# A change to a kernel

A Trainium2 kernel in raw Bass. Each change is traced through the code before it is run; then its result is given, and at the end why.

## The inputs

The reference program's inputs, by name, type and shape:

~~~text
x: float32 [6250, 256]
src: int32 [100000]
dst: int32 [100000]
edge_weight: float32 [100000]
L0_gnn_W0: float32 [256, 256]
L0_gnn_b0: float32 [256]
L0_gnn_g0: float32 [256]
L0_gnn_beta0: float32 [256]
L0_gnn_W1: float32 [256, 256]
L0_gnn_b1: float32 [256]
L0_gnn_g1: float32 [256]
L0_gnn_beta1: float32 [256]
L0_ffn_Wr: float32 [256, 8]
L0_ffn_br: float32 [8]
L0_ffn_ln_g: float32 [8, 256]
L0_ffn_ln_b: float32 [8, 256]
L0_ffn_W1: float32 [8, 256, 1024]
L0_ffn_b1: float32 [8, 1024]
L0_ffn_W2: float32 [8, 1024, 256]
L0_ffn_b2: float32 [8, 256]
L1_gnn_W_self: float32 [256, 256]
L1_gnn_b_self: float32 [256]
L1_gnn_W_msg: float32 [256, 256]
L1_gnn_b_msg: float32 [256]
L1_gnn_ln_gamma: float32 [256]
L1_gnn_ln_beta: float32 [256]
L1_ffn_attention_mask: float32 [8, 1, 1, 512]
L1_ffn_wr: float32 [256, 1]
L1_ffn_br: float32 [1]
L1_ffn_w1: float32 [256, 1024]
L1_ffn_b1: float32 [1024]
L1_ffn_w2: float32 [1024, 256]
L1_ffn_b2: float32 [256]
~~~

## The kernel

This version passes the check below. Parts that the changes do not touch are left out, as marked.

~~~python
from contextlib import ExitStack
import numpy as np
import concourse.bass as bass
from concourse import mybir
ALU = mybir.AluOpType
ACT = mybir.ActivationFunctionType
AX = mybir.AxisListType.X
F32 = mybir.dt.float32
BF16 = mybir.dt.bfloat16
F16 = mybir.dt.float16
U16 = mybir.dt.uint16
I32 = mybir.dt.int32
P = 128
# ... lines 14 to 24 left out
PAIR = 2
# ... lines 26 to 29 left out
HALF, QUARTERS = 4, 4
CH = EC
PLAN = HALF * QUARTERS
SPLIT = 8
GC = CH // SPLIT
LAYERS = SPLIT // 2
SEGS = SPLIT * NT
BIG = CH // PAIR
PIECES = -(-(BIG + SEGS) // PLAN) * PLAN
COLUMNS = PAIR * PIECES
AHEAD = 2 * HALF * PAIR
REACH = GC // PAIR + NT
MID = EC // 2
# ... lines 43 to 58 left out
BATCH = 7
BATCHES = GC // BATCH
assert CH % SU == 0 and EU == 2 * PAIR and HALF * PAIR < EU * LAG and LAG < GROUPS and GC % PAIR == 0 and CH * P >= E and CH < 1 << 10 and 2 * PIECES < 1 << 13
assert SPLIT * GC == CH and MID % GC == 0 and GC <= P and BATCHES * BATCH == GC and BATCHES % 2 == 0 and LAST < P
# ... lines 63 to 65 left out
class Chain:
    def __init__(self, eng, sem):
        self.eng, self.sem, self.n, self.base = eng, sem, 0, 0
    def done(self, ins):
        ins.then_inc(self.sem, 1)
        self.n += 1
    def settle(self, but=0):
        self.eng.wait_ge(self.sem, self.base + self.n - but)
    def link(self, ins):
        self.done(ins)
# ... lines 76 to 81 left out
def gate(eng, sem, value, passed):
    eng.wait_ge(sem, value)
# ... lines 84 to 88 left out
class Program:
    def __init__(self, nc, ctx):
        self.nc, self.ctx, self.names, self.stage = nc, ctx, 0, ""
    def sb(self, name, shape, dt=F32, ctx=None):
        return (ctx or self.ctx).enter_context(self.nc.sbuf_tensor(self.stage + name, shape, dt))
    def ps(self, name, shape, ctx):
        return ctx.enter_context(self.nc.psum_tensor(self.stage + name, shape, F32))
    def sem(self, name, ctx):
        return self.nc.alloc_semaphore(self.stage + name)
def sort_edges_and_normalize(p, io, dram):
    nc = p.nc
    with ExitStack() as ctx:
# ... lines 101 to 106 left out
        ones_row = p.plan[:, 0:GC // 2].bitcast(F16)
# ... lines 108 to 111 left out
        before = p.sb("before16", [P, P], F16, ctx)
        before_twice = p.plan[0:NT, GC:GC + TWICE].bitcast(F32)
# ... lines 114 to 129 left out
        hot = lambda ap: ap.rearrange("p (c m) -> p c m", c=BATCH)
        in_ranks = ranks[:].rearrange("p k c -> p (k c)")
        in_mask = mask[:].rearrange("p u c -> p (u c)").bitcast(F32)
        lane_hot = [hot(in_ranks[:, slot * BATCH * P:(slot + 1) * BATCH * P]) for slot in range(SLOTS - 1)]
        lane_hot.append(hot(in_mask[:, 0:BATCH * P]))
        col_hot, values = ([hot(take(BATCH * GC)) for slot in range(SLOTS)] for k in range(2))
        edge_lane, edge_col = [take(EC), p.rec1[:, 0, :]], [take(EC), p.rec1[:, 1, :]]
        edge_rec = [p.edge_row[:].bitcast(F32), p.edge_weight[:, EC:2 * EC]]
        placed = [p.ps(f"placed{k}", [P, 2, 512], ctx) for k in range(2)]
        counted = p.ps("counted", [P, 2, 512], ctx)
        small = p.ps("small", [P, 512], ctx)
        psw = [p.ps("psw", [P, 512], ctx), counted[:, 1, :]]
        s = lambda name: p.sem(name, ctx)
# ... lines 143 to 155 left out
        group_out = [placed[0][:, h, 0:GC] for h in range(2)]
        PER = 2 * BATCHES
        def columns_at(i, h, b):
            return bass.ds(2 * GC * i + GC * h + BATCH * b, BATCH)
        def wide(ap, width):
            return ap.unsqueeze(2).to_broadcast([P, BATCH, width])
        AHEAD = 2
        @block.gpsimd
        def _(pool):
# ... lines 165 to 168 left out
            c.done(nc.gpsimd.iota(p.iota[:], [[1, P]], base=0, channel_multiplier=0,
# ... lines 170 to 177 left out
            nc.gpsimd.iota(p.chunk_no[:], [[1, PIECES]], base=0, channel_multiplier=0,
                           allow_small_or_imprecise_dtypes=True).then_inc(s_const, 1)
            nc.gpsimd.iota(p.part_no[:], [[0, 1]], base=0, channel_multiplier=1,
                           allow_small_or_imprecise_dtypes=True).then_inc(s_const, 1)
            nc.gpsimd.iota(p.node_no[:], [[P, NT]], base=0, channel_multiplier=1,
                           allow_small_or_imprecise_dtypes=True).then_inc(s_const, 1)
        @block.scalar
        def _(act):
# ... lines 186 to 194 left out
            def whole(i, h):
                act.wait_ge(s_placed, SLOTS + PER * i + BATCHES * (h + 1))
                nc.scalar.activation(p.edge_local[:, bass.ds(2 * GC * i + GC * h, GC)], group_out[h],
                                     ACT.Copy).then_inc(s_whole, 1)
            def weigh(i, h, b):
# ... lines 200 to 202 left out
                for j in range(BATCH):
                    at = bass.ds(2 * GC * i + GC * h + BATCH * b + j, 1)
# ... lines 205 to 213 left out
        def _(sp):
            def load(out, source, sem):
                for a, b in ((0, EVEN), (EVEN, EROWS)):
                    sp.dma_start(out[a:b, :], source[a * EC:b * EC].rearrange("(p c) -> p c", c=EC)).then_inc(sem, 16)
                sp.dma_start(out[EROWS:EROWS + 1, 0:ETAIL],
                             source[EROWS * EC:E].rearrange("(a c) -> a c", a=1)).then_inc(sem, 16)
# ... lines 220 to 248 left out
        def _(pe):
            def place():
                with pe.Fori(0, LAYERS) as i:
                    for h in range(2):
                        pe.wait_ge(s_whole, 2 * i + h + 1)
                        for b in range(BATCHES):
# ... lines 255 to 257 left out
                            for j in range(BATCH):
                                mm = nc.tensor.matmul(group_out[h], lane_hot[slot][:, j, :], values[slot][:, j, :],
                                                      start=(b == 0 and j == 0),
                                                      stop=(b == BATCHES - 1 and j == BATCH - 1))
                            mm.then_inc(s_placed, 1)
            def count(k):
                for t in range(NT):
                    pe.wait_ge(s_mask, NT * k + t + 1)
                    for half in range(2):
                        mm = nc.tensor.matmul(counted[0:TWICE, half, 0:MID], strip[:, NT - 1 - t:NT - 1 - t + TWICE],
                                              mask[:, t % U, half * MID:(half + 1) * MID],
# ... lines 269 to 273 left out
            def rank(k):
                pe.wait_ge(s_base, k + 1)
                for t in range(NT):
# ... lines 277 to 280 left out
                    for half in range(2):
                        cols, out = slice(half * MID, (half + 1) * MID), slots[turns[t % U]][:, half, :]
                        nc.tensor.matmul(out, before[:], mask[:, t % U, cols], start=True, stop=False)
                        mm = nc.tensor.matmul(out, chosen[:, t:t + 1].to_broadcast([TWICE, P]), base[0:TWICE, cols],
# ... lines 285 to 305 left out
        def _(dve):
            c = Chain(dve, s_dve)
            M = TWICE
            def count(k):
                with dve.Fori(0, STEPS) as i:
                    for u in range(U):
                        t = U * i + u
                        dve.wait_ge(s_counted, NT * k + t + 1)
                        nc.vector.tensor_scalar(mask[:, u, :], win[:], p.iota[:, bass.ds(t, 1)], None,
                                                ALU.is_equal).then_inc(s_mask, 1)
                dve.wait_ge(s_counted, U + NT * (k + 1))
                by_group = lambda ap: ap[0:M, :].rearrange("p (g c) -> p g c", g=SPLIT)
                for g in range(SPLIT):
                    half, at = divmod(g * GC, MID)
                    c.done(nc.vector.tensor_tensor_scan(running[0:M, g * GC:(g + 1) * GC], ones_row[0:M, :],
                                                        counted[0:M, half, at:at + GC], 0.0, ALU.mult, ALU.add))
                c.settle()
                nc.vector.tensor_copy(full[0:M, :], by_group(running)[:, :, GC - 1]).then_inc(s_full, 1)
# ... lines 324 to 329 left out
                for h, rows_of in enumerate((slice(0, 64), slice(64, M))):
                    bounds = p.bounds[rows_of, k, :, :]
                    of = lambda ap: ap[rows_of, 0:SPLIT].rearrange("p (b h) -> p b h", h=2)[:, :, h]
                    c.link(nc.vector.tensor_scalar(bounds[:, :, 0], p.chunk_no[rows_of, 0:LAYERS], float(2 * GC * P),
                                                   float(h * GC * P), ALU.mult, ALU.add))
# ... lines 335 to 337 left out
                c.link(nc.vector.tensor_tensor(by_group(base_i), by_group(running),
                                               start[0:M, :].unsqueeze(2).to_broadcast([M, SPLIT, GC]), ALU.add))
# ... lines 340 to 344 left out
            def rank(k):
                def make(t, u):
                    nc.vector.tensor_scalar(mask[:, u, :], win[:], p.iota[:, bass.ds(t, 1)], None,
                                            ALU.is_equal).then_inc(s_again, 1)
# ... lines 349 to 376 left out
            def place():
                with dve.Fori(0, LAYERS) as i:
                    for h in range(2):
                        for b in range(BATCHES):
                            slot, n, at = (BATCHES * h + b) % SLOTS, PER * i + BATCHES * h + b, columns_at(i, h, b)
                            dve.wait_ge(s_placed, n + 1)
                            nc.vector.tensor_tensor(col_hot[slot], p.chunk_no[:, 0:GC].unsqueeze(1).to_broadcast([P, BATCH, GC]),
                                                    wide(edge_col[0][:, at], GC), ALU.is_equal).then_inc(s_col, 1)
                            nc.vector.tensor_tensor(lane_hot[slot], p.iota[:].unsqueeze(1).to_broadcast([P, BATCH, P]),
                                                    wide(edge_lane[0][:, at], P), ALU.is_equal).then_inc(s_lane, 1)
# ... lines 387 to 423 left out
            with dve.Fori(0, STEPS) as i:
                for u in range(U):
                    norm.take(flat(xb[:, bass.ds(U * i + u, 1), :]), U * i + u).then_inc(s_dve, 1)
# ... lines 427 to 431 left out
class RowNorm:
    def __init__(self, p, ctx, room=None):
        self.p = p
        tag = f"n{p.names}"
        p.names += 1
        sizes = {"stats": [P, NT, 6], "mean": [P, NT], "half": [P, NT], "var": [P, NT], "rstd": [P, NT], "shift": [P, NT]}
        self.stats, self.mean, self.half, self.var, self.rstd, self.shift = room.rooms if room else (
            p.sb(tag + name, size, F32, ctx) for name, size in sizes.items())
        self.rooms = (self.stats, self.mean, self.half, self.var, self.rstd, self.shift)
        self.s_var = p.sem(tag + "s_var", ctx)
        self.s_std = p.sem(tag + "s_std", ctx)
        self.s_shift, self.s_by_dve, self.s_by_act = (p.sem(tag + x, ctx) for x in ("s_shift", "s_by_dve", "s_by_act"))
    def take(self, row, t):
        return self.p.nc.vector.bn_stats(self.stats[:, bass.ds(t, 1), :].rearrange("p a s -> p (a s)"), row)
    def finish(self, dve, c, part=0, t=slice(0, NT), shift=False):
        v, st = self.p.nc.vector, self.stats[:, t, :]
        mean, half, var, rstd = (x[:, t] for x in (self.mean, self.half, self.var, self.rstd))
        c.done(v.tensor_tensor(mean, st[:, :, 1], st[:, :, 4], ALU.add))
        c.done(v.tensor_tensor(half, st[:, :, 1], st[:, :, 4], ALU.subtract))
# ... lines 451 to 453 left out
        c.done(v.tensor_tensor(half, half, half, ALU.mult))
        c.done(v.tensor_scalar(var, var, 4.0 / D, None, ALU.mult))
        c.settle()
        c.link(v.tensor_tensor(var, var, half, ALU.add))
# ... lines 458 to 469 left out
    def apply(self, dve, buf, out):
# ... lines 471 to 473 left out
        with dve.Fori(0, STEPS) as i:
            for u in range(self.BY_DVE):
                t = bass.ds(U * i + u, 1)
                v.tensor_scalar(flat(out[:, t, :]), flat(buf[:, t, 0:D]), self.mean[:, t], self.rstd[:, t],
                                ALU.subtract, ALU.mult).then_inc(self.s_by_dve, 1)
    def apply_rest(self, act, buf, out):
        act.wait_ge(self.s_shift, 1)
        with act.Fori(0, STEPS) as i:
            for u in range(self.BY_DVE, U):
                t = bass.ds(U * i + u, 1)
# ... lines 484 to 492 left out
def send_steps(sp, made, dram, buf, sem):
    with sp.Fori(0, STEPS) as i:
        for counted, per in made:
            sp.wait_ge(counted, per * i + per)
        sp.dma_start(dram[bass.ds(P * U * i, P * U), :].rearrange("(t p) d -> p t d", p=P),
                     buf[:, bass.ds(U * i, U), 0:D]).then_inc(sem, 16)
class Binning:
    def __init__(self, p, ctx, bins, chunks):
        self.p, self.bins, self.chunks = p, bins, chunks
        tag = f"b{p.names}"
        p.names += 1
        self.count = p.sb(tag + "count", [P, bins], F32, ctx)
        self.start = p.sb(tag + "start", [P, bins], F32, ctx)
        self.total = p.sb(tag + "total", [P, 2 * bins + 2], F32, ctx)
        self.total_i = p.sb(tag + "total_i", [P, bins + 1], I32, ctx)
        self.full = p.sb(tag + "full", [P, bins + 1], F32, ctx)
        self.cum = p.sb(tag + "cum", [P, bins], F32, ctx)
        self.onesb = p.sb(tag + "onesb", [P, bins], F32, ctx)
        self.ended = p.sb(tag + "ended", [P, chunks], F32, ctx)
        self.ps = p.ps(tag + "ps", [P, 512], ctx)
        self.psrow = p.ps(tag + "psrow", [P, 1024], ctx)
        self.s_count = p.sem(tag + "s_count", ctx)
        self.s_sums = p.sem(tag + "s_sums", ctx)
        self.s_whole = p.sem(tag + "s_whole", ctx)
        self.s_cum = p.sem(tag + "s_cum", ctx)
        self.s_ended = p.sem(tag + "s_ended", ctx)
        self.s_row = p.sem(tag + "s_row", ctx)
    def products(self, pe, k, count, s_count):
        p, nc, B = self.p, self.p.nc, self.bins
        pe.wait_ge(s_count, k + 1)
        nc.tensor.matmul(self.ps[:, 0:B], p.before[:], self.count[:], start=True, stop=True)
        nc.tensor.matmul(self.ps[:, 64:64 + B], p.ones[:], self.count[:], start=True, stop=True)
        nc.tensor.matmul(self.ps[0:B, 128:129], self.count[:], p.ones[:, 0:1], start=True, stop=True).then_inc(self.s_sums, 1)
        pe.wait_ge(self.s_whole, k + 1)
        nc.tensor.matmul(self.ps[0:B, 192:193], p.upto[0:B, 0:B], self.full[0:B, B:B + 1],
# ... lines 528 to 534 left out
    def starts(self, dve, c, k, shift, chunk):
# ... lines 536 to 540 left out
        c.done(nc.vector.tensor_copy(self.start[:], self.ps[:, 0:B]))
        c.done(nc.vector.tensor_scalar(self.total[:, 0:B], self.ps[:, 64:64 + B], float(chunk - 1), None, ALU.add))
        c.done(nc.vector.tensor_scalar(self.total[0:B, B:B + 1], self.ps[0:B, 128:129], float(chunk - 1), None, ALU.add))
# ... lines 544 to 551 left out
        c.link(nc.vector.tensor_scalar(self.cum[:], self.cum[:], float(chunk), -1.0, ALU.mult, ALU.add))
        c.link(nc.vector.tensor_tensor(self.start[:], self.start[:], self.cum[:], ALU.add))
    def table(self, dve, c, k, row):
        p, nc, B, M = self.p, self.p.nc, self.bins, self.chunks
        dve.wait_ge(self.s_cum, k + 1)
        c.link(nc.vector.tensor_copy(self.total[0:B, B + 1:B + 2], self.ps[0:B, 192:193]))
        nc.vector.tensor_scalar(self.ended[0:B, :], p.chunk_no[0:B, 0:M], self.total[0:B, B + 1:B + 2], None,
                                ALU.is_ge).then_inc(self.s_ended, 1)
        dve.wait_ge(self.s_row, k + 1)
        c.link(nc.vector.tensor_scalar(row[0:1, 0:M], self.psrow[0:1, 0:M], float(B - 1), None, ALU.min))
def at_least_one(eng, value, most):
    register = eng.alloc_register()
    eng.reg_alu(register, value, 1, ALU.max)
    return eng.snap(register, min_val=1, max_val=most)
HOSTED = LAYERS * 2 * BATCHES
HOT_SLOTS = 3
BEHIND = 2
def place_turns():
    col = [m * 23 // 14 for m in range(HOSTED)]
# ... lines 571 to 578 stand in the diff
        parts = [room[:, a:z] for a, z in zip(starts, starts[1:])]
        self.tiles_used = -(-starts[-1] // D)
        assert self.tiles_used <= NT - 1
        hot = lambda ap: ap.rearrange("p (c m) -> p c m", c=BATCH)
        self.lane_hot = [hot(ap) for ap in parts[0:HOT_SLOTS]]
        self.col_hot = [hot(ap) for ap in parts[HOT_SLOTS:HOT_SLOTS + 2]]
        self.values = [ap.rearrange("p (c f m) -> p c f m", c=BATCH, f=2) for ap in parts[HOT_SLOTS + 2:]]
        self.out = [p.ps(f"hosted{k}", [P, 512], ctx)[:, 0:2 * GC] for k in range(2)]
        self.lane, self.col = p.rec1[:, 0, :], p.rec1[:, 1, :]
        self.fields = [p.edge_weight[:, EC:2 * EC], p.edge_weight[:, 0:EC]]
        self.s_lane, self.s_col, self.s_scaled, self.s_placed, self.s_whole, self.s_back = (
            p.sem("h_" + x, ctx) for x in ("s_lane", "s_col", "s_scaled", "s_placed", "s_whole", "s_back"))
    def make_columns(self, dve, m):
# ... lines 592 to 604 stand in the diff
        if b == 0 and group >= 2:
            pe.wait_ge(self.s_whole, group - 1)
        pe.wait_ge(self.s_lane, m + 1)
        pe.wait_ge(self.s_scaled, m + 1)
        for j in range(BATCH):
            mm = self.p.nc.tensor.matmul(self.out[group % 2], self.lane_hot[m % HOT_SLOTS][:, j, :],
                                         self.values[m % HOT_SLOTS][:, j, :, :].rearrange("p f m -> p (f m)"),
                                         start=(b == 0 and j == 0), stop=(b == BATCHES - 1 and j == BATCH - 1))
        mm.then_inc(self.s_placed, 1)
    def act(self, act, h1):
        p, nc = self.p, self.p.nc
        def weigh(m):
            act.wait_ge(self.s_col, m + 1)
            if m >= HOT_SLOTS:
                act.wait_ge(self.s_placed, m - HOT_SLOTS + 1)
            for j in range(BATCH):
                for f, field in enumerate(self.fields):
                    last = nc.scalar.activation(self.values[m % HOT_SLOTS][:, j, f, :], self.col_hot[m % 2][:, j, :], ACT.Copy,
                                                scale=field[:, BATCH * m + j:BATCH * m + j + 1])
            last.then_inc(self.s_scaled, 1)
        def whole(group):
            act.wait_ge(self.s_placed, BATCHES * (group + 1))
            nc.scalar.activation(p.rec1[:, :, GC * group:GC * (group + 1)],
                                 self.out[group % 2].rearrange("p (f c) -> p f c", f=2), ACT.Copy).then_inc(self.s_whole, 1)
        LATE = 1
        for m in range(HOSTED):
            weigh(m)
            if m >= BATCHES and m % BATCHES == LATE:
                whole(m // BATCHES - 1)
        whole(SPLIT - 1)
        act.wait_ge(self.s_placed, HOSTED)
        act.dma_start(p.xb[:, 0:self.tiles_used, :], tiles(h1, 0, self.tiles_used)).then_inc(self.s_back, 16)
        act.wait_ge(self.s_back, 16)
def sum_over_edges(p, source, order, weighted, fresh, own=None, centre=(), hosts=False):
    nc, v = p.nc, p.nc.vector
    with ExitStack() as ctx:
        counts_too = fresh and not weighted
        cols = D + 1 if counts_too else D
        fields = 2 if weighted else 1
        got = p.sb("got", [P, SU, cols], F32, ctx)
# ... lines 645 to 651 stand in the diff
                    for half in range(2)]
# ... lines 653 to 659 stand in the diff
        s_ready, s_built, s_onehot, s_sum = s("s_ready"), s("s_built"), s("s_onehot"), s("s_sum")
        s_landed, s_free = s("s_landed"), s("s_free")
        if centre:
            middle = p.sb("middle", [P, len(centre)], F32, ctx)
            s_totals, s_middle, s_centred = s("s_totals"), s("s_middle"), s("s_centred")
        if own is not None:
            own_rhs, own_biases = own
            own_row, own_flip, own_bias = p.moe_b2[:, 0:2, :], p.moe_b2[:, 2:4, :], p.moe_b2[0:1, 4, :]
            ps_flip = [p.ps(f"own_ps_flip{q}", [P, 512], ctx) for q in range(2)]
            ps_own = [p.ps(f"own_ps{q}", [P, 512], ctx) for q in range(2)]
            banks = banks + ps_flip + ps_own
            s_put, s_flip, s_copied, s_own, s_taken, s_kept = (
                s("own_" + x) for x in ("s_put", "s_flip", "s_copied", "s_own", "s_taken", "s_kept"))
        plan = p.plan[0:1, 0:PIECES // PLAN * (PLAN + QUARTERS)].rearrange("a (g v) -> a g v", v=PLAN + QUARTERS)
        freed = p.plan[0:1, PIECES // PLAN * (PLAN + QUARTERS):]
        if fresh:
            room = p.acc[:].rearrange("p t d -> p (t d)")
            at = 0
            M = TWICE
# ... lines 679 to 682 left out
            dense = [take(CH), p.rec1[:, 1, :]][0:fields]
# ... lines 684 to 687 left out
            dense_flip = [take(SPLIT * P, GC) for k in range(fields)]
            chunk, above, below = (take(PIECES) for k in range(3))
            pick, inside = [take(PIECES, GC) for r in range(PAIR)], [take(PIECES) for r in range(PAIR)]
# ... lines 691 to 701 left out
            cell, cell_i = p.sb("cell", [P, 6 * LAYERS + 1 + 2 * PAIR], F32, ctx), p.sb("cell_i", [P, 2 * LAYERS], I32, ctx)
            minus, halved = ([cell[:, 6 * LAYERS + 1 + PAIR * n + r:6 * LAYERS + 2 + PAIR * n + r] for r in range(PAIR)]
# ... lines 704 to 710 left out
            def wide(n):
                return [banks[2 * n + h][:, 0:z - a] for h, (a, z) in enumerate(parts)]
            def by_column(table):
                return table[:, 0:COLUMNS].rearrange("p (n r) -> p n r", r=PAIR)
            count_row = banks[7][0:1, 0:CH // EU]
# ... lines 716 to 718 left out
        def over_steps(eng, step):
            if hosted:
                for i in range(STEPE):
                    step(i, None)
            elif own is None:
# ... lines 724 to 731 left out
        def _(sp):
            if fresh:
                sp.wait_ge(s_plan, 3)
            def step(i):
                _, used = nc.values_load_multi_w_load_instructions(
                    freed[:, bass.ds(GROUPS * i, GROUPS)], (mybir.EngineType.SP,), min_val=0, max_val=PIECES // HALF,
                    skip_runtime_bounds_check_because="the table counts groups of four pieces, from one up")
                for h in range(GROUPS):
                    if not (isinstance(i, int) and h < LAG):
                        sp.wait_ge(s_sum, at_least_one(sp, used[h], PIECES // HALF))
# ... lines 742 to 747 left out
        def _(act):
            if fresh:
                for k in range(fields):
                    act.wait_ge(s_turned, k + 1)
                    for n in range(2):
                        nc.scalar.activation(dense_flip[k][:, 512 * n:512 * (n + 1)], banks[2 * k + n][0:GC, :],
                                             ACT.Copy).then_inc(s_kept_flip, 1)
                def clear(a, b):
                    nc.scalar.activation(room[:, a:b], p.eps[:].to_broadcast([P, b - a]), ACT.Copy,
# ... lines 757 to 773 left out
            def step(t, q):
                rows_of = flat(p.xb[:, bass.ds(t, 1), :])
# ... lines 776 to 783 left out
            if hosted:
                hosted.act(act, source)
        @block.gpsimd
        def _(pool):
            if counts_too:
# ... lines 789 to 791 left out
            for g in range(CH // EU):
                if g >= GROUPS:
                    pool.wait_ge(s_free, g - GROUPS + 1)
                for c in range(EU * g, EU * (g + 1)):
                    pool.indirect_dma_start(got[:, c % SU, 0:D], None, source,
                                            bass.IndirectOffsetOnAxis(ap=p.edge_row[:, c:c + 1], axis=0)
                                            ).then_inc(s_got[g % GROUPS], 16)
        @block.tensor
        def _(pe):
            if fresh:
                def turn(k):
                    for g in range(SPLIT):
                        last = nc.tensor.transpose(banks[2 * k + g // 4][0:GC, g % 4 * P:(g % 4 + 1) * P],
                                                   dense[k][:, g * GC:(g + 1) * GC], p.ident[:])
                    last.then_inc(s_turned, 1)
                pe.wait_ge(s_dense, 1)
                for k in range(fields):
                    turn(k)
                pe.wait_ge(s_layer, 1)
                pe.wait_ge(s_kept_flip, 2 * fields)
                for bank in banks[0:6]:
# ... lines 813 to 827 left out
                pe.wait_ge(s_pick, PAIR * SPLIT)
                for g, (first, end) in enumerate(reach):
                    for k in range(fields):
                        for r in range(PAIR):
                            for out, (a, z) in zip(wide(PAIR * k + r), parts):
# ... lines 833 to 840 left out
            def step(i, q):
                turn = flat(plan[:, bass.ds(i, 1), :])
                _, where = nc.values_load_multi_w_load_instructions(
                    turn[:, 0:PLAN], (mybir.EngineType.PE,), min_val=0, max_val=SU // PAIR - 1,
                    skip_runtime_bounds_check_because="the plan holds remainders by SU // PAIR")
# ... lines 846 to 848 left out
                for k in range(QUARTERS):
                    pe.wait_ge(s_landed, at_least_one(pe, need[k], CH // EU))
                    pe.wait_ge(s_onehot, QUARTERS * i + k + 1)
                    pe.wait_ge(s_added[HALF - 1], QUARTERS * i + k + 1)
                    for j in range(HALF):
                        pair = got_pairs[:, bass.ds(where[k * HALF + j], 1), :, :].rearrange("p a r d -> p (a r) d")
                        for r in range(PAIR):
                            mm = nc.tensor.matmul(sums[k % 2][j], onehot[:, ((k % 2) * HALF + j) * PAIR + r, :],
                                                  pair[:, r, :], start=(r == 0), stop=(r == PAIR - 1))
                    mm.then_inc(s_sum, 1)
                    if hosted:
                        for m, turn_of in enumerate(place_turns()[2]):
                            if turn_of == QUARTERS * i + k:
                                hosted.place(pe, m)
# ... lines 863 to 877 left out
        def _(dve):
            def unpack(c):
                whole = p.rec1[:, 0, :] if weighted else p.edge_local[:, 0:CH]
# ... lines 881 to 885 left out
            def segments(c):
# ... lines 887 to 890 left out
                number = p.chunk_no[0:M, :]
# ... lines 892 to 896 left out
                for r in range(PAIR):
                    c.done(v.tensor_scalar(minus[r], p.part_no[:], -1.0, -float(P * r), ALU.mult, ALU.add))
                    c.done(v.tensor_scalar(halved[r], p.part_no[:], -float(r), 1.0 / PAIR, ALU.add, ALU.mult))
# ... lines 900 to 904 left out
                c.done(v.scalar_tensor_tensor(out=at_start, in0=number[:, 0:L], scalar=float(2 * NT), in1=whole[:, :, 0],
                                              op0=ALU.mult, op1=ALU.add))
                c.done(v.scalar_tensor_tensor(out=at_end, in0=number[:, 0:L], scalar=float(2 * NT), in1=whole[:, :, 1],
                                              op0=ALU.mult, op1=ALU.add))
                for b in range(L):
                    c.done(v.tensor_scalar(groups[b], number[:, 0:CH // EU], float(EU // PAIR), float(EU // PAIR - 1), ALU.mult, ALU.add))
# ... lines 911 to 917 left out
                for b in range(L):
                    if b >= 2:
                        dve.wait_ge(s_low, b - 1)
                    v.tensor_scalar(ended[b % 2], number, at_end[:, b:b + 1], None, ALU.is_ge).then_inc(s_ended, 1)
                    if b >= 2:
                        dve.wait_ge(s_high, b - 1)
                    v.tensor_scalar(started[b % 2], number, at_start[:, b:b + 1], None, ALU.is_ge).then_inc(s_started, 1)
            def tiles_of_pieces(c):
                tile = p.tile_of[0][0:1, 0:PIECES]
                dve.wait_ge(s_tiles, LAYERS)
                for source, (a, b) in zip(wide(0), parts):
                    c.done(v.tensor_tensor(chunk[:, a:b], p.chunk_no[:, a:b], source, ALU.subtract))
                    c.done(v.tensor_scalar(tile[:, a:b], source[0:1, :], float(SEGS - 1), None, ALU.min))
                c.done(v.memset(freed[:, 0:LAG], 1))
                c.done(v.tensor_scalar(freed[:, LAG:], p.chunk_no[0:1, 0:CH // EU - LAG], float(EU // PAIR),
                                       float(EU // PAIR - 1), ALU.mult, ALU.add))
# ... lines 934 to 937 left out
                for out, n in ((above, 1), (below, 2)):
                    for source, (a, b) in zip(wide(n), parts):
                        c.done(v.scalar_tensor_tensor(out=out[:, a:b], in0=chunk[:, a:b], scalar=float(PAIR * P), in1=source,
                                                      op0=ALU.mult, op1=ALU.subtract))
                c.settle()
                for g, (first, end) in enumerate(reach):
                    for r in range(PAIR):
                        v.tensor_scalar(pick[r][:, first:end], chunk[0:GC, first:end], -float(GC // PAIR * g),
                                        halved[r][0:GC, :], ALU.add, ALU.is_equal).then_inc(s_pick, 1)
# ... lines 947 to 949 left out
                dve.wait_ge(s_pick, PAIR * SPLIT)
# ... lines 951 to 954 left out
            def plans(c):
                numbers = chunk[0:1, :]
                c.done(v.tensor_single_scalar(freed[:, LAG:], freed[:, LAG:], 2, ALU.arith_shift_right))
                c.link(v.tensor_scalar(row_i, numbers, float((1 << 16) * PAIR // SU + 1), None, ALU.mult))
                v.tensor_scalar(freed[:, LAG:], freed[:, LAG:], 1.0, None, ALU.add).then_inc(s_plan, 1)
                c.link(v.tensor_single_scalar(row_i, row_i, 16, ALU.arith_shift_right))
                v.scalar_tensor_tensor(out=plan[:, :, 0:PLAN], in0=row_i.rearrange("a (g v) -> a g v", v=PLAN),
                                       scalar=-float(SU // PAIR), in1=numbers.rearrange("a (g v) -> a g v", v=PLAN),
                                       op0=ALU.mult, op1=ALU.add).then_inc(s_plan, 1)
                dve.wait_ge(s_plan, 2)
                last = numbers.rearrange("a (g q j) -> a g q j", q=QUARTERS, j=HALF)[:, :, :, HALF - 1]
                quarter = row_i[:, 0:PIECES // HALF].rearrange("a (g q) -> a g q", q=QUARTERS)
# ... lines 967 to 969 left out
                for r in range(PAIR):
                    c.done(v.tensor_scalar(inside[r], above, minus[r], None, ALU.is_ge))
                c.settle()
                for r in range(PAIR):
# ... lines 974 to 977 left out
                for r in range(PAIR):
                    for n, (a, b) in enumerate(parts):
                        c.done(v.scalar_tensor_tensor(out=by_column(p.edge_local)[:, a:b, r], in0=wide(r)[n], scalar=1.0,
                                                      in1=inside[r][:, a:b], op0=ALU.add, op1=ALU.mult))
                        if weighted:
                            c.done(v.tensor_copy(by_column(p.edge_weight)[:, a:b, r], wide(PAIR + r)[n]))
                c.done(v.memset(p.edge_local[:, COLUMNS:], 0.0))
                if weighted:
                    c.done(v.memset(p.edge_weight[:, COLUMNS:], 0.0))
                c.settle()
                v.tensor_scalar(p.edge_local[:], p.edge_local[:], 1.0, None, ALU.subtract).then_inc(s_placed, 1)
                dve.wait_ge(s_placed, 1)
            TURN = HALF * PAIR
            def build(half, c, built):
                out = onehot[:, half * TURN:(half + 1) * TURN, :]
                if weighted:
                    v.tensor_copy(now[:, half, 0, :], p.edge_local[:, bass.ds(c, TURN)]).then_inc(s_built, 1)
                    v.tensor_copy(now[:, half, 1, :], p.edge_weight[:, bass.ds(c, TURN)]).then_inc(s_built, 1)
                    dve.wait_ge(s_built, 2 * built)
# ... lines 997 to 1006 stand in the diff
            elif counts_too:
                v.memset(got[:, :, D:D + 1], 1.0).then_inc(s_ready, 1)
            if fresh:
                c = Chain(dve, s_dve)
                unpack(c)
# ... lines 1012 to 1017 stand in the diff
            if not fresh:
                v.memset(p.acc[:], 0.0).then_inc(s_added[HALF - 1], 1)
            else:
                v.memset(spare[:, 2:4], 0.0).then_inc(s_added[HALF - 1], 1)
                dve.wait_ge(s_zeroed, 4)
            def step(g):
                _, tile_regs = nc.values_load_multi_w_load_instructions(
                    p.tile_of[0][0:1, bass.ds(PLAN * g, PLAN)], (mybir.EngineType.DVE,),
                    min_val=0, max_val=NT - 1,
                    skip_runtime_bounds_check_because="the table counts the tiles that ended, and is cut at NT - 1")
                for k in range(QUARTERS):
                    turn = QUARTERS * g + k + 1
                    if not hosted:
                        turn = dve.snap(turn)
                    dve.wait_ge(s_sum, turn)
                    for j in range(HALF):
                        if j == 0:
                            dve.wait_ge(s_added[HALF - 1], turn + 1)
                        else:
                            dve.wait_ge(s_added[j - 1], turn)
                        a = p.acc[:, bass.ds(tile_regs[k * HALF + j], 1), 0:cols].rearrange("p a d -> p (a d)")
                        v.tensor_tensor(a, a, sums[k % 2][j], ALU.add).then_inc(s_added[j], 1)
                    build(k % 2, PAIR * PLAN * g + (k + 2) * TURN, turn + 2)
                    if hosted:
                        for n, make in enumerate((hosted.make_columns, hosted.make_lanes)):
# ... lines 1043 to 1045 left out
            if hosted:
# ... lines 1047 to 1052 left out
class Project:
    def __init__(self, p, ctx, rhs, cols, put, take, then):
        self.p, self.rhs, self.cols, self.put, self.take, self.then = p, rhs, cols, put, take, then
        n = len(rhs)
        self.slots = p.sb("pr_rows", [P, U, n, D], F32, ctx)
        self.flip = p.sb("pr_flip", [P, U, n * D], F32, ctx)
        self.spare = p.sb("pr_spare", [P, 6], F32, ctx)
        self.ps_flip = [p.ps(f"pr_psflip{i}", [P, 512], ctx) for i in range(4)]
        self.ps_out = [p.ps(f"pr_psout{i}", [P, 512], ctx) for i in range(4)]
        self.s_put, self.s_flip, self.s_copied, self.s_out, self.s_taken = (
            p.sem(f"pr_{x}", ctx) for x in ("s_put", "s_flip", "s_copied", "s_out", "s_taken"))
# ... lines 1064 to 1072 left out
    def dve(self, dve, c):
        p, n = self.p, len(self.rhs)
        follows = self.then is not None
        def put(t, u):
            for ins in self.put(t, [self.slots[:, u, k, :] for k in range(n)]):
                ins.then_inc(self.s_put, 1)
# ... lines 1079 to 1136 left out
def gnn_dense(p, wk, mean_of_edges, row_bias, gamma, beta, func, residual, copy, left=None, shift=True, counted=False):
    nc, v = p.nc, p.nc.vector
    with ExitStack() as ctx:
# ... lines 1140 to 1148 left out
        ps_flip = [p.ps(f"g_psflip{i}", [P, 512], ctx) for i in range(BANKS)]
        ps_out = [p.ps(f"g_psout{i}", [P, 512], ctx) for i in range(BANKS)]
        s = lambda name: p.sem("g_" + name, ctx)
# ... lines 1152 to 1188 left out
        def _(act):
# ... lines 1190 to 1219 left out
            if residual is not None:
# ... lines 1221 to 1223 left out
                elif shift:
# ... lines 1225 to 1284 left out
def route_to_experts(p):
    nc, v = p.nc, p.nc.vector
    with ExitStack() as outer:
        logits = p.sb("r_logits", [P, NT, EX], F32, outer)
        with ExitStack() as ctx:
# ... lines 1290 to 1293 left out
            ps_flip = [p.ps(f"r_psflip{i}", [P, 512], ctx) for i in range(4)]
            ps_out = [p.ps(f"r_psout{i}", [P, 512], ctx) for i in range(4)]
            s_dve, s_columns, s_flip, s_copied, s_out, s_taken, s_total, s_base = (
                p.sem("r_" + x, ctx) for x in ("s_dve", "s_columns", "s_flip", "s_copied", "s_out", "s_taken",
# ... lines 1298 to 1336 left out
            def _(dve):
# ... lines 1338 to 1341 left out
                wide = lambda ap: ap.unsqueeze(2).to_broadcast([P, NT, EX])
                across = lambda ap: ap.unsqueeze(1).to_broadcast([P, NT, EX])
# ... lines 1344 to 1361 left out
        with ExitStack() as ctx:
# ... lines 1363 to 1370 left out
            s_dve, s_gap, s_exp = (p.sem("r2_" + n, ctx) for n in ("s_dve", "s_gap", "s_exp"))
            block = ctx.enter_context(nc.Block())
            def wide(ap):
                return ap.unsqueeze(2).to_broadcast([P, NT, EX])
# ... lines 1375 to 1382 left out
            def _(dve):
                c = Chain(dve, s_dve)
                c.link(v.tensor_scalar(expert[:, 0, :], p.iota[:, 0:EX], -float(EX), None, ALU.add))
                c.link(v.tensor_copy(expert[:, 1:NT, :], expert[:, 0:1, :].to_broadcast([P, NT - 1, EX])))
# ... lines 1387 to 1394 left out
                for k, hot in enumerate((hot0, hot1)):
                    c.link(v.tensor_reduce(top[k][:], values[:], AX, ALU.max))
                    c.link(v.tensor_tensor(tmp[:], values[:], wide(top[k][:]), ALU.is_equal))
                    c.link(v.tensor_tensor(tmp[:], tmp[:], expert[:], ALU.mult))
                    c.link(v.tensor_reduce(first[:], tmp[:], AX, ALU.min))
                    c.link(v.tensor_tensor(hot[:], expert[:], wide(first[:]), ALU.is_equal))
# ... lines 1401 to 1429 left out
def dispatch(p, into, places, choices):
    nc = p.nc
    with ExitStack() as ctx:
        s_sent = p.sem("d_s_sent", ctx)
# ... lines 1434 to 1442 left out
        def _(pool):
            limit = last_index(pool, places - 1)
            for t in range(NT):
# ... lines 1446 to 1450 left out
                for k in range(choices):
                    pool.indirect_dma_start(into[0:places, :], bass.IndirectOffsetOnAxis(ap=p.place_i[:, k, t:t + 1], axis=0),
# ... lines 1453 to 1455 left out
def combine(p, source, choices, share, norm, sent, normed):
    nc, v = p.nc, p.nc.vector
    with ExitStack() as ctx:
        got = p.sb("c_got", [P, U, TOP, D], F32, ctx)
        s = lambda name: p.sem("c_" + name, ctx)
# ... lines 1461 to 1491 left out
        def _(pool):
            for t in range(NT):
                if t >= U:
                    pool.wait_ge(s_used, t - U + 1)
                for k in range(choices):
                    pool.indirect_dma_start(got[:, t % U, k, :], None, source,
                                            bass.IndirectOffsetOnAxis(ap=p.place_i[:, k, t:t + 1], axis=0)
# ... lines 1499 to 1504 left out
def ffn(p, source, result, count, weights, experts, func):
    nc, v = p.nc, p.nc.vector
    W1, W2, b1, b2 = weights
    with ExitStack() as ctx:
# ... lines 1509 to 1521 left out
        ps_x = [p.ps(f"f_ps_x{i}", [P, KB, FT], ctx) for i in range(2)]
        ps_h = [p.ps(f"f_ps_h{i}", [P, 2, FT], ctx) for i in range(HB // 2)]
        ps_y = [p.ps(f"f_ps_y{i}", [P, 2, D], ctx) for i in range(2)]
        s = lambda name: p.sem("f_" + name, ctx)
# ... lines 1526 to 1541 left out
        def expert(eng, t):
            return eng.value_load(p.tile_plan[0:1, bass.ds(t, 1), 0], min_val=0, max_val=EX - 1)
        @block.sync
        def _(sp):
            x_dram = source.rearrange("(t p c) d -> t p c d", p=P, c=2)
            y_dram = result[0:count * FT, :].rearrange("(t p c) d -> t p c d", p=P, c=2)
            def at(ap, t):
                return ap[bass.ds(t, 1)].rearrange("a p c d -> (a p) c d")
            def load_x(t, k):
                sp.dma_start(xin[:, k, :, :], at(x_dram, t)).then_inc(s_x[k], 16)
            def plan(t, n):
                _, values = nc.values_load_multi_w_load_instructions(
                    p.tile_plan[0:1, bass.ds(t, n), :].rearrange("a n v -> a (n v)"), (mybir.EngineType.SP,),
                    min_val=0, max_val=EX - 1,
                    skip_runtime_bounds_check_because="the plan holds expert numbers below EX and zeros and ones")
                return [values[2 * j:2 * j + 2] for j in range(n)]
            def load_w1(k, e, new):
                sp.dma_start(w1[:, k, :, :], W1[bass.ds(e, 1)].rearrange("a (b p) h -> (a p) b h", p=P),
                             cond=new).then_inc(s_w1[k], 16)
            def load_w2(k, e, new):
                sp.dma_start(w2[:, k, :, :], W2[bass.ds(e, 1)].rearrange("a (b p) d -> (a p) b d", p=P),
# ... lines 1563 to 1653 left out
        def _(act):
            def tile(t, k, uses, left):
                if experts:
                    e = expert(act, t)
                for j in range(HB):
                    bias = flat(b1[:, bass.ds(e, 1), j:j + 1]) if experts else b1[:, j:j + 1]
# ... lines 1660 to 1664 left out
        def _(dve):
            def evacuate(t, k, uses):
# ... lines 1667 to 1669 left out
                for kb in range(KB):
                    if experts:
                        ins = v.tensor_scalar(xT[:, k, kb, :], ps_x[k][:, kb, :], p.ln_g[:, kb, bass.ds(e, 1)],
                                              p.ln_b[:, kb, bass.ds(e, 1)], ALU.mult, ALU.add)
                    else:
                        ins = v.tensor_copy(xT[:, k, kb, :], ps_x[k][:, kb, :])
                    ins.then_inc(s_xT, 1)
# ... lines 1677 to 1679 left out
            def tile(t, k, uses, left):
# ... lines 1681 to 1687 left out
                for blk in range(2):
                    bias = flat(b2[:, bass.ds(e, 1), :]) if experts else b2[:]
                    v.tensor_tensor(y[:, k, blk, :], ps_y[k][:, blk, :], bias, ALU.add).then_inc(s_y, 1)
            over_tiles(dve, tile)
def modulate_half(p, pair, out, wr, weights):
    nc, v = p.nc, p.nc.vector
    with ExitStack() as outer:
# ... lines 1695 to 1698 left out
        s_weights, s_base, s_kept = (p.sem("h_" + n, outer) for n in ("s_weights", "s_base", "s_kept"))
        with ExitStack() as ctx:
            junk = p.sb("h_junk", [P, D], F32, ctx)
            s_dots = p.sem("h_s_dots", ctx)
# ... lines 1703 to 1739 left out
        with ExitStack() as ctx:
# ... lines 1741 to 1745 left out
            many = p.edge_local[:, 0:WAYS * NT].rearrange("p (w t) -> p w t", w=WAYS)
            nums, enough, steps_up = (p.sb("h_" + n, [P, WAYS], F32, ctx)
                                              for n in ("nums", "enough", "steps_up"))
            ps_n = p.ps("h_ps_n", [P, 512], ctx)
            s_dve, s_n, s_sum, s_hot, s_found = (p.sem("h2_" + n, ctx) for n in ("s_dve", "s_n", "s_sum", "s_hot", "s_found"))
# ... lines 1751 to 1758 left out
            ps_found = p.ps("h_ps_found", [P, 512], ctx)
# ... lines 1760 to 1786 left out
            def _(dve):
# ... lines 1788 to 1801 left out
                c.done(v.tensor_scalar(pad[:], p.iota[:, 0:MOD_COLS], float(P), p.part_no[:, 0:1], ALU.mult, ALU.add))
# ... lines 1803 to 1807 left out
                c.done(v.tensor_copy(five[:, :, 1], p.part_no[:, 0:1].to_broadcast([P, NT])))
# ... lines 1809 to 1813 left out
                def search(r, values, first):
                    c.link(v.memset(at, first))
                    for n in range(ROUNDS):
                        step = float((WAYS + 1) ** (ROUNDS - 1 - n))
                        c.link(v.tensor_scalar(steps_up[:], p.iota[:, 1:WAYS + 1], step, at, ALU.mult, ALU.add))
                        c.link(v.tensor_tensor(many, values.unsqueeze(1).to_broadcast([P, WAYS, NT]),
                                               steps_up[:].unsqueeze(2).to_broadcast([P, WAYS, NT]), ALU.is_ge))
# ... lines 1821 to 1831 left out
                c.done(v.tensor_scalar(tie[:], high[:], at, None, ALU.is_equal))
# ... lines 1833 to 1840 left out
                v.tensor_scalar(tie[:], low[:], at, None, ALU.is_equal).then_inc(s_n, 1)
# ... lines 1842 to 1865 left out
                for i in range(STEPS):
                    t = slice(U * i, U * i + U)
                    c.done(v.tensor_tensor(column_hot[:, t, :], p.iota[:, 0:MOD_COLS].unsqueeze(1).to_broadcast([P, U, MOD_COLS]),
                                           high[:, t].unsqueeze(2).to_broadcast([P, U, MOD_COLS]), ALU.is_equal))
                    c.done(v.tensor_tensor(lane_hot[:, t, :], p.iota[:].unsqueeze(1).to_broadcast([P, U, P]),
                                           low[:, t].unsqueeze(2).to_broadcast([P, U, P]), ALU.is_equal))
                    c.settle()
                    v.tensor_tensor(carried[i], column_hot[:, t, :].unsqueeze(2).to_broadcast([P, U, 5, MOD_COLS]),
                                    five[:, t, :].unsqueeze(3).to_broadcast([P, U, 5, MOD_COLS]), ALU.mult).then_inc(s_hot, 1)
# ... lines 1875 to 1885 left out
        with ExitStack() as ctx:
# ... lines 1887 to 1893 left out
            ps_x = [p.ps(f"f_ps_x{i}", [P, KB, FT], ctx) for i in range(2)]
            ps_h = [p.ps(f"f_ps_h{i}", [P, 2, FT], ctx) for i in range(HB // 2)]
            ps_y = [p.ps(f"f_ps_y{i}", [P, 2, D], ctx) for i in range(2)]
            s = lambda name: p.sem("f_" + name, ctx)
# ... lines 1898 to 1903 left out
            def _(pool):
                limit = last_index(pool, N - 1)
                for t in range(MOD_TILES):
                    for blk in range(2):
                        pool.indirect_dma_start(held(t)[:, blk, :, :].rearrange("p k d -> p (k d)"), None, pair,
                                                bass.IndirectOffsetOnAxis(ap=token[:, 2 * t + blk:2 * t + blk + 1], axis=0)
# ... lines 1910 to 2005 left out
        p.ident, p.before, p.upto, p.ones, p.iota = (p.sb(n, [P, P]) for n in ("ident", "before", "upto", "ones", "iota"))
        p.chunk_no, p.part_no, p.node_no = p.sb("chunk_no", [P, PIECES]), p.sb("part_no", [P, 1]), p.sb("node_no", [P, NT])
# ... lines 2008 to 2010 left out
        p.edge_local, p.edge_weight = (p.sb(n, [P, COLUMNS + AHEAD]) for n in ("edge_local", "edge_weight"))
# ... lines 2012 to 2073 left out
~~~

## The check

Each version is built for the chip and then run in the instruction-level simulator with its race detector on. The run must end, and the outputs must be finite and agree with the reference within bounds. A version can fail by a data race, a semaphore race, a deadlock, NaN or inf, wrong values, a read of memory that it has not written, or a refusal by the build. The simulator fills memory that was never written with NaN and refuses most reads of bytes that still belong to an earlier tile. The race detector takes semaphore waits and drains, with what follows from them, as order. Queue order serves between TensorE's matmuls and transposes, except in the row-tile case below; on another engine it does not order a compute instruction's write after an earlier compute instruction's read, whatever the distance. It also counts as data races, when nothing orders them, two engines on one PSUM bank and 32-partition quadrant, reads included; two matmuls from different row tiles of one tiling mode into one bank and quadrant; and two Pool instructions in which different Q7 cores both read or both write the same 16 partitions, the cores being counted from each operand's start partition. A wait on an engine's compute instruction covers its earlier compute instructions. Most reads of SBUF or PSUM bytes last written under another tensor's name are refused, padding included.

## Change 1, to the kernel above

~~~diff
--- before.py
+++ after.py
@@ -571,8 +571,8 @@
     lane = [(46 * m + 23) // 28 for m in range(HOSTED)]
     return col, lane, [max(a, b) + BEHIND for a, b in zip(col, lane)]
 class HostedPlacing:
-    def __init__(self, p, ctx):
-        self.p = p
+    def __init__(self, p, ctx, numbers):
+        self.p, self.numbers = p, numbers
         room = p.xb[:].rearrange("p t d -> p (t d)")
         widths = HOT_SLOTS * [BATCH * P] + 2 * [BATCH * GC] + HOT_SLOTS * [2 * BATCH * GC]
         starts = [sum(widths[:n]) for n in range(len(widths) + 1)]
@@ -592,13 +592,13 @@
         if m >= 2:
             dve.wait_ge(self.s_scaled, m - 1)
         at = self.col[:, BATCH * m:BATCH * (m + 1)].unsqueeze(2).to_broadcast([P, BATCH, GC])
-        numbers = self.p.chunk_no[:, 0:GC].unsqueeze(1).to_broadcast([P, BATCH, GC])
+        numbers = self.numbers[:, 0:GC].unsqueeze(1).to_broadcast([P, BATCH, GC])
         self.p.nc.vector.tensor_tensor(self.col_hot[m % 2], numbers, at, ALU.is_equal).then_inc(self.s_col, 1)
     def make_lanes(self, dve, m):
         if m >= HOT_SLOTS:
             dve.wait_ge(self.s_placed, m - HOT_SLOTS + 1)
         at = self.lane[:, BATCH * m:BATCH * (m + 1)].unsqueeze(2).to_broadcast([P, BATCH, P])
-        numbers = self.p.iota[:].unsqueeze(1).to_broadcast([P, BATCH, P])
+        numbers = self.numbers.unsqueeze(1).to_broadcast([P, BATCH, P])
         self.p.nc.vector.tensor_tensor(self.lane_hot[m % HOT_SLOTS], numbers, at, ALU.is_equal).then_inc(self.s_lane, 1)
     def place(self, pe, m):
         group, b = divmod(m, BATCHES)
@@ -645,7 +645,7 @@
         got_pairs = got[:].rearrange("p (w r) d -> p w r d", r=PAIR)
         onehot = p.sb("onehot", [P, AHEAD, P], F32, ctx)
         spare = p.sb("spare", [P, 4], F32, ctx)
-        now = p.sb("now", [P, 2, 2, HALF * PAIR], F32, ctx) if weighted else None
+        now = p.sb("now", [P, 2, fields, HALF * PAIR], F32, ctx)
         if not counts_too:
             banks = [p.ps(f"sums{i}", [P, 512], ctx) for i in range(4)]
             sums = [[banks[2 * half + j // 2][:, j % 2 * D:(j % 2 + 1) * D] for j in range(HALF)]
@@ -653,7 +653,10 @@
         else:
             banks = [p.ps(f"sums{i}", [P, 512], ctx) for i in range(8)]
             sums = [[banks[half * HALF + j][:, 0:cols] for j in range(HALF)] for half in range(2)]
-        hosted = HostedPlacing(p, ctx) if hosts else None
+        if hosts:
+            numbers = p.ps("numbers", [P, 512], ctx)[:, 0:P]
+            s_numbers = p.sem("s_numbers", ctx)
+        hosted = HostedPlacing(p, ctx, numbers) if hosts else None
         s = lambda name: p.sem(name, ctx)
         s_got = [s(f"s_got{h}") for h in range(GROUPS)]
         s_added = [s(f"s_added{j}") for j in range(HALF)]
@@ -997,10 +1000,15 @@
                     for j in range(TURN):
                         ins = v.tensor_scalar(out[:, j, :], p.iota[:], now[:, half, 0, j:j + 1], now[:, half, 1, j:j + 1],
                                               ALU.is_equal, ALU.mult)
-                else:
-                    number = p.iota[:].unsqueeze(1).to_broadcast([P, TURN, P])
+                elif hosted:
+                    number = numbers.unsqueeze(1).to_broadcast([P, TURN, P])
                     local = p.edge_local[:, bass.ds(c, TURN)].unsqueeze(2).to_broadcast([P, TURN, P])
                     ins = v.tensor_tensor(out, number, local, ALU.is_equal)
+                else:
+                    v.tensor_copy(now[:, half, 0, :], p.edge_local[:, bass.ds(c, TURN)]).then_inc(s_built, 1)
+                    dve.wait_ge(s_built, built)
+                    for j in range(TURN):
+                        ins = v.tensor_scalar(out[:, j, :], p.iota[:], now[:, half, 0, j:j + 1], None, ALU.is_equal)
                 ins.then_inc(s_onehot, 1)
             if weighted:
                 v.tensor_tensor(own_bias, own_biases[0][0:1, :], own_biases[1][0:1, :], ALU.add).then_inc(s_ready, 1)
@@ -1012,6 +1020,9 @@
                 segments(c)
                 tiles_of_pieces(c)
                 plans(c)
+            if hosted:
+                v.tensor_copy(numbers, p.iota[:]).then_inc(s_numbers, 1)
+                dve.wait_ge(s_numbers, 1)
             for k in range(2):
                 build(k, k * TURN, k + 1)
             v.memset(spare[:, 0:2], 0.0).then_inc(s_added[HALF - 1], 1)
~~~

### Trace

1. The diff, hunk by hunk.
- Hunk 1: `HostedPlacing.__init__` takes `numbers` and keeps it as `self.numbers`.
- Hunk 2: `make_columns` and `make_lanes` read `self.numbers` (PSUM) in place of `p.chunk_no[:, 0:GC]` and `p.iota`; `s_col` and `s_lane` stay as they are.
- Hunk 3: `now` is allocated on every call, shape `[P, 2, fields, 8]`.
- Hunk 4: with `hosts`, a PSUM tensor `numbers` of `[P, 512]` fp32, sliced to `0:P`, and a semaphore `s_numbers`.
- Hunk 5: the unweighted branch of `build` splits. The hosted call compares against `numbers`. Other calls copy into `now`, count on `s_built`, then issue `TURN` = 8 `tensor_scalar` instructions into `onehot`.
- Hunk 6: a hosted call copies `p.iota` into `numbers` and waits on `s_numbers`.

2. Is there a bank for `numbers`? The Trainium skill, "PSUM — Partial Sum Buffer", gives 8 banks of 512 fp32 and warns that two engines on one bank and quadrant collide. The call sites are left out, so the hosted call's arguments are inferred.
- `counts_too` takes 8 banks, which leaves none for the two `hosted{k}` tensors. The hosted call therefore has `counts_too` false and 4 `sums` banks.
- `own` adds 4 banks, and 4 + 4 + 2 = 10 cannot have passed, so `own is None`.
- A fresh call reads `banks[7]`; with four banks that index does not exist, so the hosted call is not fresh.
- `weighted` uses `own_bias`, defined only under `own`, so it is not weighted.

The total is 4 + 2 + 1 = 7 of 8 banks, and the diff's `elif hosted` agrees with this reading.

3. Who touches the `numbers` bank? The vector engine writes it once and reads it in `build`, `make_columns` and `make_lanes`. `place` writes `self.out[group % 2]`, the summing matmuls write `sums{i}`, and `whole` reads `self.out`. Each is a separate tensor of one full 2 KiB bank, so no second engine meets `numbers`. Earlier users of that bank belong to earlier blocks, as with every other PSUM tensor allocated here.

4. Are the operands legal? The copy writes fp32, a 4-byte type, into PSUM. Each `tensor_tensor` has one PSUM input, `numbers`, and one SBUF input (`p.rec1` or `p.edge_local`), inside the limit of one PSUM tensor input. The broadcasts of `numbers` (`[128, 8, 128]` in `build`) have steps of 0 and 1 after dim 0, so no later dim steps a row. `self.numbers` is already a sliced pattern, and `[:, 0:GC]` fits because `GC <= P` is asserted.

5. Is `numbers` written before its first read? `v.tensor_copy(numbers, p.iota[:]).then_inc(s_numbers, 1)` fills columns 0 to 127 on all partitions under the new name. `dve.wait_ge(s_numbers, 1)` stands before `build(0, 0, 1)`, and `make_columns` and `make_lanes` come later inside `step`. One increment meets one wait. Columns 128 to 511 are never read. As for values, `p.iota` is `[[1, P]]` and `p.chunk_no` is `[[1, PIECES]]`, both with `base=0, channel_multiplier=0`, so their first `GC` columns are equal.

6. Which calls reach the new `else`? Those neither weighted nor hosted, which includes the `counts_too` call with its eight banks. `fields` is 1 there, so `now[:, half, 0, :]` is `[P, 8]` and index 0 is in range. In the hosted call `now` is 64 bytes per partition and unused. The weighted call keeps its shape, since `fields` is 2.

7. Counts on `s_built`. Each build adds 1.
- Prologue: `build(0, 0, 1)` makes it 1 and waits for 1; `build(1, 8, 2)` makes it 2 and waits for 2.
- In `step`, g = 0, k = 0: `turn` = 1, `built` = 3, the third build. At k = 1 it is 4.
- At g = 1, k = 3: `turn` = 8, `built` = 10, the tenth build.

The value waited for always equals the number of copies issued so far, so only that build's copy can meet it, and no wait exceeds the count. The last build reads `edge_local` up to `COLUMNS + AHEAD`, the same columns the old branch read. `built` may be a snapped value plus 2, the same kind that `s_added[HALF - 1], turn + 1` already takes. This wait closes the copy against the pointer-scalar reads after it.

8. Does the copy into `now[:, half]` overtake the reads of two builds earlier? Queue order does not cover this, so a wait is needed. Build 3 writes half 0, which build 1's eight `tensor_scalar` instructions read. Before build 3 stands `dve.wait_ge(s_sum, 1)`. The matmul that raises `s_sum` to 1 follows `pe.wait_ge(s_onehot, 1)`, and `ins.then_inc(s_onehot, 1)` sits on the last of build 1's eight, which covers the earlier seven. In general build `turn + 2` follows `s_sum >= turn`, which follows `s_onehot >= turn`, raised by build `turn` on the same half. Build 2's own wait also reaches the copy that follows build 1. The chain holds on each trip.

9. The writes to `onehot`. Half `k % 2` is slots 0 to 7 or 8 to 15. The matmuls of that turn read `((k % 2) * HALF + j) * PAIR + r`, the same eight slots, and `mm.then_inc(s_sum, 1)` sits on the last of them. `dve.wait_ge(s_sum, turn)` precedes the rewrite. `s_onehot` still rises by one per build, so the tensor engine's wait `QUARTERS * i + k + 1` is met as before. The eight outputs are disjoint `[P, P]` slices.

10. Is the copy's source ordered and the result unchanged? In the fresh call `plans` ends with the subtract on `edge_local` and `dve.wait_ge(s_placed, 1)`, before the first build. `is_equal` of `p.iota` with a per-partition fp32 scalar gives the same one-hot rows as the broadcast compare, and the padding value −1 matches no column. The form `tensor_scalar(mask, win, p.iota[:, ds], None, ALU.is_equal)` has one SBUF tensor input and a `[P, 1]` pointer scalar, as here, and both start at partition 0.

11. Neighbours and removed lines. The removed `else` held no wait. The copy into `numbers` follows either nothing or a memset on other bytes, and its wait does not depend on another engine. The copy into `now` follows the adds into `p.acc`, with which it shares no bytes. The eight `tensor_scalar` instructions may hold the port shared with the Pool engine while it issues gathers; that lock lasts one instruction, so it delays and forms no cycle.

12. Weighing. No step led to a fault that is certain or likely. The riskiest new access is the rewrite of `now[:, half, 0, :]` after earlier reads on the same engine, closed by `dve.wait_ge(s_sum, turn)` through `s_onehot`. Next is the extra bank, which fits at 7 of 8, a count that rests on the inferred arguments in step 2. The version is expected to pass.

Verdict before the run: it passes the check (chance of passing: 87 in 100).

### Result

The version passed the check.

## Why change 1 passed

A near version failed with a data race:

~~~text
PsumBankConflict: PSUM bank conflict (core 0): DVE READ(sum0_sums7) and the earlier PE WRITE(sum0_sums7) both use PSUM bank 7, partitions 0-31, and nothing orders them: the earlier instruction is PE instruction #1467 and engine DVE is only synchronized with PE instructions through #1459.
Prior Instruction I-7200 :  PE Matmult out=[dt.float32@sum0_sums7_set:[[512, 128], [1, 257]]] in=[dt.float32@sum0_got_set:R[PE_tmp_7198][[7196, 128], [1, 257]], dt.float32@sum0_onehot_set+1920:[[2048, 128], [1, 128]]] start_tensor_calc=False stop_tensor_calc=True tile_size=(128, 128) tile_position=(0, 0)  update:S[sum0_s_sum]++1
[cut]
~~~

From that version to this one:

~~~diff
--- before.py
+++ after.py
@@ -646,5 +646,5 @@
         onehot = p.sb("onehot", [P, AHEAD, P], F32, ctx)
         spare = p.sb("spare", [P, 4], F32, ctx)
-        now = p.sb("now", [P, 2, 2, HALF * PAIR], F32, ctx) if weighted else None
+        now = p.sb("now", [P, 2, fields, HALF * PAIR], F32, ctx)
         if not counts_too:
             banks = [p.ps(f"sums{i}", [P, 512], ctx) for i in range(4)]
@@ -654,6 +654,6 @@
             banks = [p.ps(f"sums{i}", [P, 512], ctx) for i in range(8)]
             sums = [[banks[half * HALF + j][:, 0:cols] for j in range(HALF)] for half in range(2)]
-        if not weighted:
-            numbers = (banks[7][:, 3 * P:4 * P] if counts_too else p.ps("numbers", [P, 512], ctx)[:, 0:P])
+        if hosts:
+            numbers = p.ps("numbers", [P, 512], ctx)[:, 0:P]
             s_numbers = p.sem("s_numbers", ctx)
         hosted = HostedPlacing(p, ctx, numbers) if hosts else None
@@ -1001,8 +1001,13 @@
                         ins = v.tensor_scalar(out[:, j, :], p.iota[:], now[:, half, 0, j:j + 1], now[:, half, 1, j:j + 1],
                                               ALU.is_equal, ALU.mult)
-                else:
+                elif hosted:
                     number = numbers.unsqueeze(1).to_broadcast([P, TURN, P])
                     local = p.edge_local[:, bass.ds(c, TURN)].unsqueeze(2).to_broadcast([P, TURN, P])
                     ins = v.tensor_tensor(out, number, local, ALU.is_equal)
+                else:
+                    v.tensor_copy(now[:, half, 0, :], p.edge_local[:, bass.ds(c, TURN)]).then_inc(s_built, 1)
+                    dve.wait_ge(s_built, built)
+                    for j in range(TURN):
+                        ins = v.tensor_scalar(out[:, j, :], p.iota[:], now[:, half, 0, j:j + 1], None, ALU.is_equal)
                 ins.then_inc(s_onehot, 1)
             if weighted:
@@ -1016,5 +1021,5 @@
                 tiles_of_pieces(c)
                 plans(c)
-            if not weighted:
+            if hosted:
                 v.tensor_copy(numbers, p.iota[:]).then_inc(s_numbers, 1)
                 dve.wait_ge(s_numbers, 1)
~~~

The weakest place was the home of `numbers`, a PSUM operand that the vector engine reads while TensorE writes sums. The deciding rule comes from the message and from the Trainium skill, "PSUM — Partial Sum Buffer": two engines that nothing orders may not use one bank and quadrant, even at disjoint columns.

The near version set `numbers = banks[7][:, 3 * P:4 * P]` under `counts_too`. That is columns 384 to 511 of `sums7`, while `sums[1][3]` fills columns 0 to 256, the `[1, 257]` of I-7200. The reading line is not named; the `tensor_tensor` in `build` is the one vector-engine read of `sums7` in this call that the diff removes. On the first turn `build(0, 16, 3)` follows `dve.wait_ge(s_sum, 1)`, which covers only the half 0 matmuls. The half 1 turn may already be writing bank 7. Its 4 × 2 = 8 matmuls match the gap from #1459 to #1467.

Here `if hosts:` gives `numbers` its own tensor, `p.ps("numbers", [P, 512], ctx)`, a whole bank that only the vector engine touches. The `counts_too` call, likely unhosted since its 8 banks leave none free, takes the new `else`, which reads only SBUF. The adds still read `sums[k % 2][j]`, after `dve.wait_ge(s_sum, turn)` for that same half. Behaviour on the chip: not run.

The trace in hindsight. The forecast was right.

Step 3 decided it: `numbers` has a whole bank used by one engine, the property that the near version lacked. Step 6 sent the eight-bank call to the `else`, and step 8 closed the rewrite of `now` through `s_onehot` and `s_sum`.

Step 2 inferred the hosted call's arguments, the call sites being left out. The pass settles that the banks fit, not that the count is 4 + 2 + 1 = 7. Step 3's remark on earlier users of the bank rested on block boundaries that are not printed, and step 10's equal results are supported by the agreement with the reference.

To carry over. When a change moves a constant operand of the vector engine into PSUM, find its bank in every call that reaches the read, and list which engines use that bank at the time. Free columns of a bank and quadrant that matmuls are writing are not safe for another engine unless something, such as a wait covering those matmuls, orders the two.
